# A change to a kernel

A Trainium2 kernel in raw Bass. Each change is traced through the code before it is run; then its result is given, and at the end why.

## The inputs

The reference program's inputs, by name, type and shape:

~~~text
x: float32 [8, 256, 512]
ctx_512: float32 [8, 256, 128]
L0_attn_W_qkv: float32 [512, 4096]
L0_attn_W_z: float32 [512, 2048]
L0_attn_W_b: float32 [512, 16]
L0_attn_W_a: float32 [512, 16]
L0_attn_conv_w: float32 [4096, 4]
L0_attn_dt_bias: float32 [16]
L0_attn_A_log: float32 [16]
L0_attn_norm_weight: float32 [128]
L0_attn_W_out: float32 [2048, 512]
L0_xattn_Wc: float32 [512, 512]
L0_xattn_bc: float32 [512]
L0_ffn_w_gate: float32 [2048, 512]
L0_ffn_w_up: float32 [2048, 512]
L0_ffn_w_down: float32 [512, 2048]
~~~

## The kernel

This version passes the check below. Parts that the changes do not touch are left out, as marked.

~~~python
from contextlib import ExitStack
import concourse.bass as bass
from concourse import mybir
F32 = mybir.dt.float32
F32R = mybir.dt.float32r
F16 = mybir.dt.float16
BF16 = mybir.dt.bfloat16
F8 = mybir.dt.float8e4
I32 = mybir.dt.int32
ALU = mybir.AluOpType
ACT = mybir.ActivationFunctionType
AX_X = mybir.AxisListType.X
P = 128
B, T, D = 8, 256, 512
KT = D // P
# ... lines 16 to 25 left out
def bcast(ap, dim, n):
    u = ap.unsqueeze(dim)
    shape = list(u.shape)
    shape[dim] = n
    return u.to_broadcast(shape)
# ... lines 31 to 37 left out
def prepare(nc, ctx, ident, neg_half, x, W_b, W_a, conv_w, dt_bias, A_log, norm_weight):
    sh = Shared()
    def keep(name, shape, dt):
        return ctx.enter_context(nc.sbuf_tensor(name, shape, dt))
# ... lines 42 to 55 left out
    with ExitStack() as st:
        def sb(name, shape, dt):
            return st.enter_context(nc.sbuf_tensor(name, shape, dt))
        def ps(name, shape, dt):
            return st.enter_context(nc.psum_tensor(name, shape, dt))
        def sem(name):
            return st.enter_context(nc.semaphore(name))
# ... lines 63 to 89 left out
        ps_t = [ps(f"ps_t{i}", [P, D], F32) for i in range(2)]
# ... lines 91 to 325 left out
def delta_rule(nc, sh, W_qkv, W_z, out_t):
    with ExitStack() as st:
        def sb(name, shape, dt):
            return st.enter_context(nc.sbuf_tensor(name, shape, dt))
        def sem(name):
            return st.enter_context(nc.semaphore(name))
# ... lines 332 to 400 left out
        r_split, diag_done, rk_ps, k_done = sem("r_split"), sem("diag_done"), sem("rk_ps"), sem("k_done")
        z_th_done, z_mul, z_done = sem("z_th_done"), sem("z_mul"), sem("z_done")
        gate_done = sem("gate_done")
        def two(name):
            return [sem(f"{name}{s}") for s in S]
# ... lines 406 to 448 left out
        with nc.Block() as block:
# ... lines 450 to 480 left out
            def _(pe):
                def project(n, g, p, first, last):
                    tok = bass.ds(N2 * p, N2)
                    for part in range(first, last):
                        j, k = part // KT, part % KT
                        if k == 0:
                            pe.wait_ge(w_lo_done, TILES * g + j + 1)
                            if j < 2:
                                pe.wait_ge(decay_done[j], n + 1)
                            elif j < 4:
                                pe.wait_ge(out_done[j - 2], n + 1)
                            else:
                                pe.wait_ge(proj_ev, TILES * n + j - 1)
                        cols = slice(P * j, P * j + P)
                        out = proj[j % 2][:, :]
                        pe.matmul(out, w_lo[:, k, cols], sh.xn_hi[:, k, tok], start=(k == 0), stop=False)
                        pe.matmul(out, w_hi[:, k, cols], sh.xn_lo[:, k, tok], start=False, stop=False)
                        product = pe.matmul(out, w_hi[:, k, cols], sh.xn_hi[:, k, tok], start=False, stop=(k == KT - 1))
                        if k == KT - 1:
                            product.then_inc(proj_ps, 1)
                def decay_sums(n):
                    pe.wait_ge(k_done, n + FIRST)
# ... lines 503 to 509 left out
                def scores(n):
                    pe.wait_ge(k_done, n + FIRST)
# ... lines 512 to 680 left out
            def _(act):
                def tile_copy(n, j):
# ... lines 683 to 691 left out
                    else:
                        act.wait_ge(z_done, n + 1 + FIRST)
                        act.activation(z_raw[:, j - 4, :], src, ACT.Copy).then_inc(proj_ev, 1)
                def split(g, j):
                    act.wait_ge(w_in[j % 2], 16 * (TILES // 2 * g + j // 2 + 1))
                    act.activation(w_hi[:, :, P * j:P * j + P], w_raw[j % 2][:, :, :], ACT.Copy).then_inc(w_hi_done, 1)
# ... lines 698 to 705 left out
                def step(n, project, next_g):
# ... lines 707 to 714 left out
                    for s in S:
                        act.wait_ge(kk_done[s], n + 1)
                        act.activation(kk_off[s][:, :], bank_a[s][:, 1, :], ACT.Copy).then_inc(kk_off_done[s], 1)
                    for s in S:
                        act.wait_ge(qk_done[s], n + 1)
                        act.activation(qk_off[s][:, :], bank_b[s][:, 1, :], ACT.Copy).then_inc(qk_off_done[s], 1)
                    if project:
                        tile_copy(n, 0)
                    for s in S:
                        act.wait_ge(t0_ps[s], n + 1)
                        act.activation(inv[s][:, :, :].rearrange("p (a h) c -> p a (h c)", a=2),
                                       bank_b[s][:, 0:2, :].bitcast(F16), ACT.Copy).then_inc(t_done[s], 1)
                    for s in S:
                        act.wait_ge(v_ps[s], n + 1)
                        act.activation(v_r[s][:, :, :], bank_a[s][:, 0:2, :], ACT.Copy)
                        act.activation(v[s][:, :, :], bank_a[s][:, :, :], ACT.Copy).then_inc(v_done[s], 1)
                    if project:
                        tile_copy(n, 1)
                    for l in range(LEVELS):
                        for s in S:
                            if l < LEVELS - 1:
                                act.wait_ge(t_ps[s], (LEVELS - 1) * n + l + 1)
                                act.activation(inv[s][:, :, :], bank_b[s][:, :, :], ACT.Copy).then_inc(t_done[s], 1)
                        for s in S:
                            act.wait_ge(x_ps[s], LEVELS * n + l + 1)
                            if l < LEVELS - 1:
                                act.activation(inv_t[s][:, :, :], bank_a[s][:, :, :], ACT.Copy).then_inc(x_done[s], 1)
                            else:
                                act.activation(inv_r[s][:, :, :], bank_a[s][:, :, :], ACT.Copy).then_inc(x_done[s], 1)
# ... lines 744 to 752 left out
                    def w_copy(k):
                        for s in S:
                            act.wait_ge(w_ps[s], 4 * n + 2 * k + 1)
                            act.activation(w[s][:, 2 * k:2 * k + 2, :], bank_c[s][:, 0:2, :],
                                           ACT.Copy).then_inc(w0_done[s], 1)
# ... lines 758 to 764 left out
                    for s in S:
                        act.wait_ge(v2_done[s], n + 1)
                        act.activation(v_r[s][:, :, :], v[s][:, 2:4, :], ACT.Copy).then_inc(vr_done[s], 1)
# ... lines 768 to 777 left out
                    for s in S:
                        act.wait_ge(o_ps[s], 2 * n + 1)
                        act.activation(o[s][:, 0:2, :], bank_a[s][:, 0:2, :], ACT.Copy).then_inc(o0_done[s], 1)
# ... lines 781 to 792 left out
            def _(dve):
# ... lines 794 to 807 left out
                def split(j, count):
                    dve.wait_ge(w_hi_done, count)
                    cols = slice(P * j, P * j + P)
                    dve.tensor_tensor(w_lo[:, :, cols], w_raw[j % 2][:, :, :], w_hi[:, :, cols].bitcast(F32),
                                      ALU.subtract).then_inc(w_lo_done, 1)
# ... lines 813 to 817 left out
                def variances(n):
                    for s in S:
                        dve.wait_ge(oss_done[s], n + 1)
                        dve.wait_ge(gate_done, 4 * n + 1)
                        dve.tensor_tensor(o_var[s][:, :].rearrange("p (k e) -> p k e", k=2),
                                          o_ss[s][:, :].rearrange("p (k e) -> p k e", k=2),
                                          bcast(q_last[:, 1, 2 * s:2 * s + 2], 2, 2), ALU.mult).then_inc(ovar[s], 1)
# ... lines 825 to 846 left out
                def step(n, project, next_g):
# ... lines 848 to 859 left out
                    def start(s):
                        dve.wait_ge(level_done[s], LEVELS * n + 1)
                        dve.tensor_tensor(inv_t[s][:, :, :], ident4, a_level[s][:, 0, :, :],
                                          ALU.subtract).then_inc(x0_done[s], 1)
# ... lines 864 to 882 left out
                    for l in range(LEVELS):
                        for s in S:
                            dve.wait_ge(r_ps[s], LEVELS * n + l + 1)
                            dve.tensor_tensor(i_less_r[s][:, :, :], ident4, bank_c[s][:, :, :],
                                              ALU.subtract).then_inc(r_done[s], 1)
# ... lines 888 to 902 left out
                    def take_residual(k):
                        for s in S:
                            dve.wait_ge(aw_ps[s], 2 * n + k + 1)
                            dve.tensor_tensor(resid[s][:, 0:2, :], v[s][:, 2 * k:2 * k + 2, :], bank_b[s][:, 0:2, :],
                                              ALU.subtract).then_inc(res_done[s], 1)
# ... lines 908 to 941 left out
                    if project:
                        dve.wait_ge(rk_ps, n + 1 + FIRST)
                        dve.wait_ge(silu_done, 3 * n + 3)
                        dve.tensor_tensor(k_unit[:, :], qkv[:, 1, :], proj[0][:, :], ALU.mult).then_inc(k_done, 1)
# ... lines 946 to 952 left out
                    for s in S:
                        dve.wait_ge(o_ps[s], 2 * n + 2)
                        dve.wait_ge(off_done[s], n + 1)
                        dve.tensor_tensor(o[s][:, 2:4, :], bank_c[s][:, 0:2, :], o_off[s][:, :, :],
                                          ALU.subtract).then_inc(o1_done[s], 1)
# ... lines 958 to 977 left out
            def _(pool):
                def normalise(n):
# ... lines 980 to 982 left out
                    for s in S:
                        pool.wait_ge(opow[s], n + 1)
                        pool.tensor_tensor(o_scale[s][:, :].rearrange("p (k e) -> p k e", k=2),
                                           o_pow[s][:, :].rearrange("p (k e) -> p k e", k=2),
                                           bcast(q_last[:, 0, 2 * s:2 * s + 2], 2, 2), ALU.mult).then_inc(oscale[s], 1)
# ... lines 988 to 997 left out
                def step(n, project):
# ... lines 999 to 1012 left out
                    if project:
# ... lines 1014 to 1023 left out
                        pool.tensor_tensor(r_lo[:, :], r_norm[:, 4:8], r_hi[:, :].bitcast(F32), ALU.subtract).then_inc(r_split, 1)
# ... lines 1025 to 1036 left out
def attend(nc, ident, neg_half, x, ctx_in, out_t, W_out, Wc, bc, w_gate, w_up, w_down, x2_dram, xq_dram, wq_dram):
    HEADS, GROUPS, HD = 16, 4, 32
    PER = HEADS // GROUPS
    SCALE = float(HD) ** -0.5
    KO = HV
    KE = KO // 2
    U = range(2)
    E = range(2)
    QB = 32
# ... lines 1046 to 1049 left out
    with ExitStack() as st:
        def sb(name, shape, dt):
            return st.enter_context(nc.sbuf_tensor(name, shape, dt))
        def sem(name):
            return st.enter_context(nc.semaphore(name))
        def two(name):
            return [sem(f"{name}{u}") for u in U]
        wo_hi = sb("wo_hi", [P, KO, D], F32R)
        wo_lo = sb("wo_lo", [P, KO, D], F32R)
        wc_hi = sb("wc_hi", [P, KT, D], F32R)
        wc_lo = sb("wc_lo", [P, KT, D], F32R)
        bc_row = sb("bc_row", [P, D], F32)
# ... lines 1062 to 1068 stand in the diff
        x_in = [sb(f"x_in{u}", [P, D], F32) for u in U]
        x1 = [sb(f"x1_{u}", [P, D], F32) for u in U]
# ... lines 1071 to 1077 stand in the diff
        rstd = [sb(f"rstd1_{u}", [P, 1], F32) for u in U]
        neg_max = [sb(f"neg_max{u}", [P, PER], F32) for u in U]
        shift = [sb(f"shift{u}", [P, PER], F32) for u in U]
        sums = [sb(f"sums{u}", [P, PER], F32) for u in U]
        r_sums = [sb(f"r_sums{u}", [P, PER], F32) for u in U]
        probs = [sb(f"probs{u}", [P, PER, T], F32) for u in U]
        probs_t = [sb(f"probs_t{u}", [P, 2, PER, P], F32) for u in U]
        mix_hi = [sb(f"mix_hi{u}", [P, KT, P], F32R) for u in U]
        mix_lo = [sb(f"mix_lo{u}", [P, KT, P], F32R) for u in U]
        q_stats = [sb(f"q_stats{u}", [P, 6], F32) for u in U]
# ... lines 1088 to 1094 stand in the diff
        wq_raw = [sb(f"wq_raw{i}", [P, D], F32) for i in range(RAW)]
        wq_y = [sb(f"wq_y{i}", [P, D], F32) for i in range(2)]
        wq_step = sb("wq_step", [P, D], F32)
        wq_t = sb("wq_t", [P, D], F32)
        wq_q = [sb(f"wq_q{i}", [P, D], BF16) for i in range(2)]
# ... lines 1100 to 1106 stand in the diff
        ps_s = [[st.enter_context(nc.psum_tensor(f"ps_s{u}{i}", [P, 2 * T], F32)) for i in range(2)] for u in U]
        ps_v = [st.enter_context(nc.psum_tensor(f"ps_v{u}", [P, KT, P], F32)) for u in U]
        ps_y = st.enter_context(nc.psum_tensor("ps_y", [P, D], F32))
        ps_t = st.enter_context(nc.psum_tensor("ps_c", [P, D], F32))
        wo_in = [sem(f"wo_in{i}") for i in range(4)]
# ... lines 1112 to 1123 stand in the diff
                                                                two("pt0_done"), two("pt1_done"), two("pv_ps"))
        mhi_done, mlo_done, c_ps, x2_done, x2_dma = (two("mhi_done"), two("mlo_done"), two("c_ps"), two("x2_done"),
                                                     two("x2_dma"))
        q_var_done, q_rstd_done, xm_done, x_blocks, xy_done, x8_done, xq_done, xq_dma = (
            two("q_var_done"), two("q_rstd_done"), two("xm_done"), two("x_blocks"), two("xy_done"), two("x8_done"),
            two("xq_done"), two("xq_dma"))
        wq_in, wq_dma = [sem(f"wq_in{i}") for i in range(RAW)], two("wq_dma")
        wq_blocks, wq_scaled, wq_steps, wq_round, wq_done = (sem("wq_blocks"), sem("wq_scaled"), sem("wq_steps"),
                                                             sem("wq_round"), sem("wq_done"))
        def by_block(ap):
            return ap.rearrange("p (n q) -> p n q", q=QB)
        def last_tile(b, c, u):
            return (b, c, 0) if u else (b, c - 1, 1) if c else (b - 1, GROUPS - 1, 1)
        o_by_batch = out_t.rearrange("n s d c -> (n s) d c")[4:, :, :].rearrange("(g b) d (e t) -> b e d g t", b=B, e=2)
        with nc.Block() as block:
            @block.sync
            def _(sp):
# ... lines 1141 to 1149 left out
                def load_context(b):
                    sp.wait_ge(rep_done, b)
                    sp.dma_start(ctx_k[:, :, :], ctx_in[bass.ds(b, 1), :, :].rearrange("a (k t) c -> t (a k) c", t=P)
                                 ).then_inc(ctx_k_in, 16)
                def load_values(b):
                    for u in U:
                        sp.wait_ge(pv_ps[u], GROUPS * b)
                    sp.dma_start(ctx_v[:, :, :], ctx_in[bass.ds(b, 1), :, :].rearrange("a (k t) c -> t (a k) c", t=P)
                                 ).then_inc(ctx_v_in, 16)
                def load_chunk(b, i):
# ... lines 1160 to 1162 left out
                    if i < 4:
                        rows = (w_gate, w_up)[i // 2].rearrange("(n p) d -> n p d", p=P)
# ... lines 1165 to 1174 left out
                def store_tokens(b, u):
                    sp.wait_ge(x2_done[u], b + 1)
                    sp.dma_start(x2_dram[bass.ds(2 * b + u, 1), :, :].rearrange("a p d -> (a p) d"),
                                 x2[u][:, :]).then_inc(x2_dma[u], 16)
# ... lines 1179 to 1227 left out
                for u in U:
                    sp.dma_start(wc_raw[u], Wc.rearrange("(u o p) c -> u p o c", p=P, o=2)[u]).then_inc(wc_in, 16)
                sp.dma_start(bc_row[:, :], bc.partition_broadcast(P)).then_inc(wc_in, 16)
# ... lines 1231 to 1258 left out
            def _(pe):
                PIECES = 4 * KE // 2
                def project(b, first, last):
                    for piece in range(first, last):
                        u, e, i = piece // KE, piece // (KE // 2) % 2, piece % (KE // 2)
                        if isinstance(b, int) and b == 0 and e == 0:
                            pe.wait_ge(wo_lo_done, 2 * i + 2)
                        if i == 0:
                            pe.wait_ge(o_lo_done[e], 2 * b + u + 1)
                            if e == 0:
                                pe.wait_ge(x1_done[1 - u], b + u)
                        for g in (2 * i, 2 * i + 1):
                            k = 2 * g + e
                            begin, end = e == 0 and g == 0, e == 1 and g == KE - 1
                            pe.matmul(ps_y[:, :], o_lo[e][:, g, :], wo_hi[:, k, :], start=begin, stop=False)
                            pe.matmul(ps_y[:, :], o_hi[e][:, g, :], wo_lo[:, k, :], start=False, stop=False)
                            product = pe.matmul(ps_y[:, :], o_hi[e][:, g, :], wo_hi[:, k, :], start=False, stop=end)
                        if i == KE // 2 - 1:
                            product.then_inc(y_ps[u] if e else o_used, 1)
                def queries(b, u):
                    pe.wait_ge(xn_done[u], b + 1)
                    pe.wait_ge(*((q_done[0], b + 1) if u else (k_done, 2 * b + 1)))
                    for c in range(KT):
                        last = pe.transpose(ps_t[:, P * c:P * c + P], xn[u][:, P * c:P * c + P], ident[:, :])
                    last.then_inc(t_ps[u], 1)
                def keys(b, half):
                    if half == 0:
                        pe.wait_ge(rep_done, b + 1)
                        pe.wait_ge(x2_done[1], max(b - 1, 0) if isinstance(b, int) else b - 1)
                    else:
                        pe.wait_ge(q_done[1], b + 1)
                    for i in range(2):
                        for k in range(2):
                            rows = k_rep[:, k, 2 * half + i, :, :].rearrange("p j d -> p (j d)")
                            last = pe.transpose(ps_t[:, T * i + P * k:T * i + P * k + P], rows, ident[:, :])
                    last.then_inc(k_ps, 1)
                def scores(b, c, u):
                    if c in (0, 2):
                        pe.wait_ge(k_done, 2 * b + 1 + c // 2)
                    if c == 0:
# ... lines 1299 to 1307 stand in the diff
                    for k in range(2):
                        for j in range(PER):
                            last = pe.transpose(ps_s[u][k][:, P * j:P * j + P], probs[u][:, j, P * k:P * k + P], ident[:, :])
                    last.then_inc(pt_ps[u], 1)
                def mix(b, c, u):
                    if c == 0:
                        pe.wait_ge(mlo_done[u], b)
                        pe.wait_ge(ctx_v_in, 16 * (b + 1))
                    for k in range(2):
                        pe.wait_ge((pt0_done, pt1_done)[k][u], GROUPS * b + c + 1)
                        for j in range(PER):
                            last = pe.matmul(ps_v[u][HD * j:HD * j + HD, c, :], ctx_v[:, k, HD * c:HD * c + HD],
                                             probs_t[u][:, k, j, :], start=(k == 0), stop=(k == 1))
                    last.then_inc(pv_ps[u], 1)
                def combine(b, u):
# ... lines 1323 to 1325 left out
                    if u == 0:
                        pe.wait_ge(k_done, min(2 * b + 4, 2 * B) if isinstance(b, int) else 2 * b + 4)
                    else:
                        pe.wait_ge(x2_done[0], b + 1)
                    for k in range(KT):
                        pe.matmul(ps_t[:, :], mix_lo[u][:, k, :], wc_hi[:, k, :], start=(k == 0), stop=False)
                        pe.matmul(ps_t[:, :], mix_hi[u][:, k, :], wc_lo[:, k, :], start=False, stop=False)
                        last = pe.matmul(ps_t[:, :], mix_hi[u][:, k, :], wc_hi[:, k, :], start=False, stop=(k == KT - 1))
                    last.then_inc(c_ps[u], 1)
                AHEAD = KE // 2
                def step(b, before, after, further):
                    done = AHEAD
                    for c in range(GROUPS):
                        for u in U:
                            scores(b, c, u)
                            if (c, u) == (0, 0):
                                if before:
                                    queries(b, 1)
                                else:
                                    project(1, 0, AHEAD)
                            if before or c + u:
                                turn_probs(*last_tile(b, c, u))
                            for piece in range(done, done + (2, 1, 1, 3, 2, 3, 2, 2)[2 * c + u]):
                                done += 1
                                if piece < PIECES and after:
                                    project(b + 1, piece, piece + 1)
                                elif piece >= PIECES and further:
                                    project(b + 2, piece - PIECES, piece - PIECES + 1)
                            if before or c + u:
                                mix(*last_tile(b, c, u))
                            if before:
                                if (c, u) == (0, 0):
                                    keys(b, 1)
                                if (c, u) in ((0, 1), (1, 0)):
                                    combine(b - 1, c)
                            if after:
                                if (c, u) == (2, 0):
                                    keys(b + 1, 0)
                                if (c, u) == (3, 0):
                                    queries(b + 1, 0)
                project(0, 0, PIECES // 2)
                pe.wait_ge(wc_in, 48)
                for o in range(KT):
                    if o >= 1:
                        pe.wait_ge(wc_t_done, o)
                    for c in range(KT):
                        last = pe.transpose(ps_t[:, P * c:P * c + P], wc_raw[o // 2][:, o % 2, P * c:P * c + P], ident[:, :])
# ... lines 1373 to 1379 stand in the diff
                keys(0, 1)
                step(0, False, True, True)
# ... lines 1382 to 1386 left out
                turn_probs(B - 1, GROUPS - 1, 1)
                mix(B - 1, GROUPS - 1, 1)
# ... lines 1389 to 1391 left out
            def _(act):
                def split(b, u, e):
                    act.wait_ge(o_in[e], 16 * (2 * b + u + 1))
                    act.wait_ge(*((y_ps[1 - u], b + u) if e else (o_used, 2 * b + u)))
                    act.activation(o_hi[e][:, :, :], o_raw[e][:, :, :], ACT.Copy).then_inc(o_hi_done[e], 1)
                def repeat_keys(b):
                    act.wait_ge(ctx_k_in, 16 * (b + 1))
                    act.wait_ge(k_ps, 2 * b)
                    for k in range(2):
                        last = act.activation(k_rep[:, k, :, :, :],
                                              bcast(ctx_k[:, k, :].rearrange("p (c d) -> p c d", c=GROUPS), 2, PER), ACT.Copy)
                    last.then_inc(rep_done, 1)
# ... lines 1404 to 1420 stand in the diff
                    for j in range(PER):
                        last = act.activation(probs[u][:, j, :], ps_s[u][j // 2][:, T * (j % 2):T * (j % 2) + T], ACT.Exp,
                                              bias=shift[u][:, j:j + 1], scale=SCALE, accum_out=sums[u][:, j:j + 1])
                    last.then_inc(exp_done[u], 1)
                def normalise(b, c, u):
                    act.wait_ge(rs_done[u], GROUPS * b + c + 1)
                    for j in range(PER):
                        last = act.activation(probs[u][:, j, :], probs[u][:, j, :], ACT.Copy, scale=r_sums[u][:, j:j + 1])
                    last.then_inc(norm_done[u], 1)
                def turned(b, c, u):
                    act.wait_ge(pt_ps[u], GROUPS * b + c + 1)
                    act.wait_ge(pv_ps[u], GROUPS * b + c)
                    act.activation(probs_t[u][:, 0, :, :].rearrange("p j s -> p (j s)"), ps_s[u][0][:, :],
                                   ACT.Copy).then_inc(pt0_done[u], 1)
                def mixed(b, u):
                    act.wait_ge(pv_ps[u], GROUPS * (b + 1))
                    act.wait_ge(c_ps[u], b)
                    act.activation(mix_hi[u][:, :, :], ps_v[u][:, :, :], ACT.Copy).then_inc(mhi_done[u], 1)
# ... lines 1439 to 1466 left out
                for i in range(WP):
                    act.wait_ge(wo_in[i % 4], 16 * (i // 4 + 1))
                    act.activation(wo_hi[:, 2 * i:2 * i + 2, :], wo_raw[i % 4], ACT.Copy).then_inc(wo_hi_done, 1)
# ... lines 1470 to 1474 left out
                for o in range(KT):
# ... lines 1476 to 1480 left out
                    act.activation(turned_rows, ps_t[:, :].rearrange("p (k t) -> p k t", k=KT), ACT.Copy).then_inc(wc_t_done, 1)
                    act.wait_ge(wc_t_done, o + 1)
                    act.activation(wc_hi[:, :, cols], turned_rows, ACT.Copy).then_inc(wc_hi_done, 1)
# ... lines 1484 to 1497 left out
                turned(B - 1, GROUPS - 1, 1)
# ... lines 1499 to 1501 left out
            def _(dve):
                def split(b, u, e):
# ... lines 1504 to 1509 stand in the diff
                    dve.wait_ge(x1b_done[u], b)
                    dve.tensor_tensor(x1[u][:, :], x_in[u][:, :], ps_y[:, :], ALU.add).then_inc(x1_done[u], 1)
# ... lines 1512 to 1523 left out
                def maxima(b, c, u):
                    dve.wait_ge(s_ps[u], GROUPS * b + c + 1)
# ... lines 1526 to 1529 left out
                    dve.wait_ge(max_done[u], GROUPS * b + c + 1)
                    dve.wait_ge(exp_done[u], GROUPS * b + c)
                    dve.tensor_scalar(shift[u][:, :], neg_max[u][:, :], SCALE, None, ALU.mult).then_inc(shift_done[u], 1)
                def reciprocals(b, c, u):
                    dve.wait_ge(exp_done[u], GROUPS * b + c + 1)
                    dve.wait_ge(norm_done[u], GROUPS * b + c)
                    dve.reciprocal(r_sums[u][:, :], sums[u][:, :]).then_inc(rs_done[u], 1)
                def turned(b, c, u):
                    dve.wait_ge(pt_ps[u], GROUPS * b + c + 1)
                    dve.wait_ge(pv_ps[u], GROUPS * b + c)
                    dve.tensor_copy(probs_t[u][:, 1, :, :].rearrange("p j s -> p (j s)"),
                                    ps_s[u][1][:, :]).then_inc(pt1_done[u], 1)
                def mixed(b, u):
                    dve.wait_ge(mhi_done[u], b + 1)
                    dve.tensor_tensor(mix_lo[u][:, :, :], ps_v[u][:, :, :], mix_hi[u][:, :, :].bitcast(F32),
                                      ALU.subtract).then_inc(mlo_done[u], 1)
                def finish(b, u):
# ... lines 1547 to 1549 left out
                    dve.tensor_tensor(x2[u][:, :], ps_t[:, :], x1b[u][:, :], ALU.add).then_inc(x2_done[u], 1)
                def token_variance(b, u):
                    dve.wait_ge(x2_done[u], b + 1)
                    dve.bn_stats(q_stats[u][:, :], x2[u][:, :])
                    dve.drain()
                    dve.bn_aggr(q_moments[u][:, :], q_stats[u][:, :])
                    dve.drain()
                    dve.tensor_scalar(q_var[u][:, :], q_moments[u][:, 1:2], LN_EPS, None, ALU.add).then_inc(q_var_done[u], 1)
# ... lines 1558 to 1569 stand in the diff
                        dve.tensor_scalar(x_pow[u][:, :].bitcast(I32), x_max[u][:, :].bitcast(I32), EXP, None,
                                          ALU.bitwise_and).then_inc(x_blocks[u], 1)
                    for u in U:
# ... lines 1573 to 1575 left out
                                          ALU.mult).then_inc(x_blocks[u], 1)
                    for u in U:
                        dve.wait_ge(x_blocks[u], 4 * b + 3)
# ... lines 1579 to 1587 stand in the diff
                    rounds = not scales or not isinstance(b, int) or 6 * b + i > 0
                    if scales:
                        n = CHUNKS * b + i
                        raw = wq_raw[i % RAW]
                        dve.wait_ge(wq_in[i % RAW], 16 * (CHUNKS // RAW * b + i // RAW + 1))
                        dve.tensor_reduce(wq_max[:, :], by_block(raw[:, :]), AX_X, ALU.max,
# ... lines 1594 to 1622 left out
                def step(b, before, after, further):
                    for c in range(GROUPS):
                        for u in U:
                            if before and (c, u) in ((1, 0), (1, 1)):
# ... lines 1627 to 1635 stand in the diff
                                split(b + 1, 1, u)
                            if after and (c, u) == (3, 1):
                                layernorm(b + 1, 1)
# ... lines 1639 to 1644 stand in the diff
                                chunk(b, (0, 1, 2, None, 3, None, 4, 5)[2 * c + u])
                            if after and (c, u) == (2, 0):
                                layernorm(b + 1, 0)
                            if before:
                                if (c, u) == (1, 1):
                                    for tile in U:
                                        token_variance(b - 1, tile)
                                if (c, u) == (2, 0):
# ... lines 1653 to 1658 stand in the diff
                for i in range(WP):
                    dve.wait_ge(wo_hi_done, i + 1)
                    part = slice(2 * i, 2 * i + 2)
                    dve.tensor_tensor(wo_lo[:, part, :], wo_raw[i % 4], wo_hi[:, part, :].bitcast(F32),
                                      ALU.subtract).then_inc(wo_lo_done, 1)
                    if i == 3:
                        split(0, 0, 1)
                split(0, 1, 0)
                residual(0, 0)
                variance(0, 0)
                for o in range(KT):
                    dve.wait_ge(wc_hi_done, o + 1)
                    cols = slice(P * o, P * o + P)
                    dve.tensor_tensor(wc_lo[:, :, cols], wc_t[o % 2][:, :].rearrange("p (k t) -> p k t", k=KT),
                                      wc_hi[:, :, cols].bitcast(F32), ALU.subtract).then_inc(wc_done, 1)
                    if o == 1:
                        split(0, 1, 1)
                residual(0, 1)
# ... lines 1677 to 1684 stand in the diff
                    step(b, True, True, True)
                step(B - 2, True, True, False)
                step(B - 1, True, False, False)
                turned(B - 1, GROUPS - 1, 1)
# ... lines 1689 to 1693 left out
                    token_variance(B - 1, u)
                token_norms(B - 1)
                token_scales(B - 1)
# ... lines 1697 to 1703 stand in the diff
                def bias(b, u):
                    pool.wait_ge(x1_done[u], b + 1)
                    pool.wait_ge(x2_done[u], b)
                    pool.tensor_tensor(x1b[u][:, :], x1[u][:, :], bc_row[:, :], ALU.add).then_inc(x1b_done[u], 1)
                def token_rstd(b, u):
                    pool.wait_ge(q_var_done[u], b + 1)
                    pool.tensor_tensor(q_rstd[u][:, :], q_var[u][:, :], neg_half[:, 0:1], ALU.pow).then_inc(q_rstd_done[u], 1)
# ... lines 1711 to 1720 stand in the diff
                def chunk(b, i):
                    scales = b is not None
                    n = CHUNKS * b + i if scales else B * CHUNKS
                    if scales:
# ... lines 1725 to 1727 left out
                        pool.tensor_tensor(by_block(wq_y[i % 2][:, :]), by_block(wq_raw[i % RAW][:, :]),
                                           bcast(wq_inv[i % 2][:, :], 2, QB), ALU.mult).then_inc(wq_scaled, 1)
                    if not scales or not isinstance(b, int) or n > 0:
# ... lines 1731 to 1736 left out
                        pool.tensor_tensor(wq_t[:, :], wq_t[:, :], wq_step[:, :], ALU.subtract).then_inc(wq_round, 1)
# ... lines 1738 to 1768 left out
                pool.wait_ge(wc_in, 48)
# ... lines 1770 to 1781 left out
def feed_forward(nc, ident_f32, x2_dram, xq_dram, wq_dram, out):
    I = 4 * D
    QB = 32
# ... lines 1785 to 1790 left out
    U = range(2)
    with ExitStack() as st:
        def sb(name, shape, dt):
            return st.enter_context(nc.sbuf_tensor(name, shape, dt))
        def sem(name):
            return st.enter_context(nc.semaphore(name))
        def two(name):
            return [sem(f"{name}{u}") for u in U]
# ... lines 1799 to 1803 left out
        x2 = [sb(f"x2f_{u}", [P, D], F32) for u in U]
# ... lines 1805 to 1819 left out
        id_done = sem("id_done")
        wgu_in, wd_in = [sem(f"wgu_in{i}") for i in range(B)], [sem(f"wd_in{i}") for i in range(B)]
        wt_ps, wt_done = two("wt_ps"), two("wt_done")
        xq_in, x2_in, y_dma = two("xqf_in"), two("x2f_in"), two("y_dma")
        xq_ps, xqt_done = sem("xq_ps"), sem("xqt_done")
        g_ps, silu_done, in_done = sem("g_ps"), sem("gsilu_done"), sem("in_done")
        i_blocks, i8_done, iq_done = sem("i_blocks"), [two(f"i8_done{u}") for u in U], sem("iq_done")
        iq_ps, iqt_done = two("iq_ps"), two("iqt_done")
        d_ps, y_done = sem("dn_ps"), sem("y_done")
        def by_block(ap):
            return ap.rearrange("p (n q) -> p n q", q=QB)
# ... lines 1831 to 1845 left out
        with nc.Block() as block:
# ... lines 1847 to 1953 left out
            def _(act):
                def tokens(m, u):
# ... lines 1956 to 1959 left out
                    act.activation(xq_t[u][:, :, :], ps_x[:, :, :], ACT.Copy).then_inc(xqt_done, 1)
# ... lines 1961 to 1966 left out
                def turned(m, u, h):
# ... lines 1968 to 1971 left out
                    act.activation(iq_t[u][:, HALF * h:HALF * h + HALF, :], ps_q[h][:, :, :], ACT.Copy).then_inc(iqt_done[h], 1)
                def slot(m, u, this, last, following):
# ... lines 1974 to 1985 left out
                    if isinstance(m, int) and 2 * m + u == 0:
                        for b in range(0, B, 2):
                            act.wait_ge(wt_ps[0], B + b // 2 + 1)
                            act.activation(down_t[:, 2 * b:2 * b + 2, :],
                                           ps_q[0][:, :, :].rearrange("p (k r) c -> p k (r c)", k=2),
                                           ACT.Copy).then_inc(wt_done[0], 1)
# ... lines 1992 to 1996 left out
            def _(dve):
# ... lines 1998 to 2002 left out
                def quantise(m, u, h):
                    n = 2 * m + u
                    i = 2 * n + h
                    half = inter[u][:, I // 2 * h:I // 2 * h + I // 2]
# ... lines 2007 to 2009 left out
                    dve.tensor_reduce(i_max[:, :], by_block(half), AX_X, ALU.max, apply_absolute_value=True).then_inc(i_blocks, 1)
# ... lines 2011 to 2024 left out
                def residual(m, u):
# ... lines 2026 to 2029 left out
                    dve.tensor_tensor(y[u][:, :], ps_d[:, :], x2[u][:, :], ALU.add).then_inc(y_done, 1)
# ... lines 2031 to 2052 left out
            def _(pool):
                pool.tensor_copy(ident[:, :], ident_f32[:, :]).then_inc(id_done, 1)
                def slot(m, u, this, last, following):
                    if this:
                        for h in range(2):
                            pool.wait_ge(id_done, 1)
                            pool.wait_ge(i8_done[u][h], m + 1)
                            half = slice(I // 2 * h, I // 2 * h + I // 2)
# ... lines 2061 to 2099 left out
~~~

## The check

Each version is built for the chip and then run in the instruction-level simulator with its race detector on. The run must end, and the outputs must be finite and agree with the reference within bounds. A version can fail by a data race, a semaphore race, a deadlock, NaN or inf, wrong values, a read of memory that it has not written, or a refusal by the build. The simulator fills memory that was never written with NaN and refuses most reads of bytes that still belong to an earlier tile. The race detector takes semaphore waits and drains, with what follows from them, as order. Queue order serves between TensorE's matmuls and transposes, except in the row-tile case below; on another engine it does not order a compute instruction's write after an earlier compute instruction's read, whatever the distance. It also counts as data races, when nothing orders them, two engines on one PSUM bank and 32-partition quadrant, reads included; two matmuls from different row tiles of one tiling mode into one bank and quadrant; and two Pool instructions in which different Q7 cores both read or both write the same 16 partitions, the cores being counted from each operand's start partition. A wait on an engine's compute instruction covers its earlier compute instructions. Most reads of SBUF or PSUM bytes last written under another tensor's name are refused, padding included.

## Change 1, to the kernel above

~~~diff
--- before.py
+++ after.py
@@ -1062,7 +1062,7 @@
         ctx_k = sb("ctx_k", [P, 2, P], F32)
         ctx_v = sb("ctx_v", [P, 2, P], F32)
         k_rep = sb("k_rep", [P, 2, GROUPS, PER, HD], F32)
-        k_blocks = sb("k_blocks", [P, GROUPS, PER, T], F32)
+        k_t = sb("k_t", [P, 2, GROUPS, T], F32R)
         o_raw = [sb(f"o_raw{e}", [P, KE, P], F32) for e in E]
         o_hi = [sb(f"o_hi{e}", [P, KE, P], F32R) for e in E]
         o_lo = [sb(f"o_lo{e}", [P, KE, P], F32R) for e in E]
@@ -1071,7 +1071,8 @@
         x1b = [sb(f"x1b_{u}", [P, D], F32) for u in U]
         x2 = [sb(f"x2_{u}", [P, D], F32) for u in U]
         xn = [sb(f"xn1_{u}", [P, D], F32) for u in U]
-        q_t = [sb(f"q_t{u}", [P, KT, P], F32) for u in U]
+        q_hi = [sb(f"q_hi{u}", [P, KT, P], F32R) for u in U]
+        q_lo = [sb(f"q_lo{u}", [P, KT, P], F32R) for u in U]
         stats = [sb(f"stats1_{u}", [P, 6], F32) for u in U]
         moments = [sb(f"moments1_{u}", [P, 2], F32) for u in U]
         var_eps = [sb(f"var_eps1_{u}", [P, 1], F32) for u in U]
@@ -1088,7 +1089,8 @@
         q_moments = [sb(f"q_moments{u}", [P, 2], F32) for u in U]
         q_var = [sb(f"q_var{u}", [P, 1], F32) for u in U]
         q_rstd = [sb(f"q_rstd{u}", [P, 1], F32) for u in U]
-        xm = [sb(f"xm{u}", [P, D], F32) for u in U]
+        xm_both = sb("xm", [P, 2, D], F32)
+        xm = [xm_both[:, u, :] for u in U]
         x_max, x_pow, x_inv, x_scale = ([sb(f"{n}{u}", [P, NB], F32) for u in U] for n in ("x_max", "x_pow", "x_inv", "x_scale"))
         x_8 = [sb(f"x_8{u}", [P, D], F8) for u in U]
         x_q = [sb(f"x_q{u}", [P, D], BF16) for u in U]
@@ -1100,7 +1102,7 @@
         wq_max, wq_pow = sb("wq_max", [P, NB], F32), sb("wq_pow", [P, NB], F32)
         wq_inv, wq_scale = ([sb(f"{n}{i}", [P, NB], F32) for i in range(2)] for n in ("wq_inv", "wq_scale"))
         wo_raw = ([probs[u][:, :, :].rearrange("p (o j) t -> p o (j t)", o=2) for u in U]
-                  + [sb("wo_raw", [P, 2, D], F32)[:, :, :], k_rep[:, :, :, :, :].rearrange("p k c j d -> p k (c j d)")])
+                  + [xm_both[:, :, :], k_rep[:, :, :, :, :].rearrange("p k c j d -> p k (c j d)")])
         WP = KO // 2
         wc_raw = [probs_t[u][:, :, :, :].rearrange("p o j t -> p o (j t)") for u in U]
         wc_t = x2
@@ -1112,12 +1114,13 @@
         wo_hi_done, wo_lo_done = sem("wo_hi_done"), sem("wo_lo_done")
         wc_in, wc_ps, wc_t_done, wc_hi_done, wc_done = (sem("wc_in"), sem("wc_ps"), sem("wc_t_done"), sem("wc_hi_done"),
                                                         sem("wc_done"))
-        k_zero, ctx_k_in, ctx_v_in, rep_done, k_ps, k_done = (sem("k_zero"), sem("ctx_k_in"), sem("ctx_v_in"),
-                                                              sem("rep_done"), sem("k_ps"), sem("k_done"))
+        ctx_k_in, ctx_v_in, rep_done, k_ps, k_hi_done, k_done = (sem("ctx_k_in"), sem("ctx_v_in"), sem("rep_done"),
+                                                                 sem("k_ps"), sem("k_hi_done"), sem("k_done"))
         o_in, o_hi_done, o_lo_done, o_used = two("o_in"), two("o_hi_done"), two("o_lo_done"), sem("o_used")
         x_dma, y_ps = two("x_dma"), two("y_ps")
         x1_done, x1b_done, stat, var_done, rstd_done, xn_done = (two("x1_done"), two("x1b_done"), two("stat1_"), two("var1_"),
                                                                  two("rstd1_done"), two("xn1_done"))
+        q_hi_done = two("q_hi_done")
         t_ps, q_done, s_ps, max_done, shift_done, exp_done = (two("t1_ps"), two("q_done"), two("s_ps"), two("max_done"),
                                                               two("shift_done"), two("exp_done"))
         rs_done, norm_done, pt_ps, pt0_done, pt1_done, pv_ps = (two("rs_done"), two("norm_done"), two("pt_ps"),
@@ -1299,9 +1302,12 @@
                         pe.wait_ge(q_done[u], b + 1)
                     pe.wait_ge(pt0_done[u], GROUPS * b + c)
                     pe.wait_ge(pt1_done[u], GROUPS * b + c)
-                    for i in range(2):
-                        last = pe.matmul(ps_s[u][i][:, :], q_t[u][:, c, :], k_blocks[:, c, 2 * i:2 * i + 2, :],
-                                         start=True, stop=True)
+                    for j in range(PER):
+                        rows = slice(HD * j, HD * j + HD)
+                        out = ps_s[u][j // 2][:, T * (j % 2):T * (j % 2) + T]
+                        pe.matmul(out, q_lo[u][rows, c, :], k_t[rows, 0, c, :], start=True, stop=False)
+                        pe.matmul(out, q_hi[u][rows, c, :], k_t[rows, 1, c, :], start=False, stop=False)
+                        last = pe.matmul(out, q_hi[u][rows, c, :], k_t[rows, 0, c, :], start=False, stop=True)
                     last.then_inc(s_ps[u], 1)
                 def turn_probs(b, c, u):
                     pe.wait_ge(norm_done[u], GROUPS * b + c + 1)
@@ -1373,7 +1379,6 @@
                     last.then_inc(wc_ps, 1)
                     project(0, PIECES // 2 + 2 * o, PIECES // 2 + 2 * o + 2)
                 pe.wait_ge(wc_t_done, KT)
-                pe.wait_ge(k_zero, 1)
                 keys(0, 0)
                 for u in U:
                     queries(0, u)
@@ -1404,17 +1409,14 @@
                 def queries(b, u):
                     act.wait_ge(t_ps[u], b + 1)
                     act.wait_ge(s_ps[u], GROUPS * b)
-                    act.activation(q_t[u][:, :, :], ps_t[:, :].rearrange("p (k t) -> p k t", k=KT),
-                                   ACT.Copy).then_inc(q_done[u], 1)
+                    act.activation(q_hi[u][:, :, :], ps_t[:, :].rearrange("p (k t) -> p k t", k=KT),
+                                   ACT.Copy).then_inc(q_hi_done[u], 1)
                 def keys(b, half):
                     act.wait_ge(k_ps, 2 * b + half + 1)
                     if not isinstance(b, int) or b:
                         act.wait_ge(s_ps[1], GROUPS * b - 2 + 2 * half)
-                    for j in range(PER):
-                        rows = slice(HD * j, HD * j + HD)
-                        last = act.activation(k_blocks[rows, 2 * half:2 * half + 2, j, :],
-                                              ps_t[rows, :].rearrange("p (c t) -> p c t", c=2), ACT.Copy)
-                    last.then_inc(k_done, 1)
+                    act.activation(k_t[:, 0, 2 * half:2 * half + 2, :], ps_t[:, :].rearrange("p (c t) -> p c t", c=2),
+                                   ACT.Copy).then_inc(k_hi_done, 1)
                 def weigh(b, c, u):
                     act.wait_ge(shift_done[u], GROUPS * b + c + 1)
                     act.wait_ge(pt_ps[u], GROUPS * b + c)
@@ -1504,6 +1506,15 @@
                     dve.wait_ge(o_hi_done[e], 2 * b + u + 1)
                     dve.tensor_tensor(o_lo[e][:, :, :], o_raw[e][:, :, :], o_hi[e][:, :, :].bitcast(F32),
                                       ALU.subtract).then_inc(o_lo_done[e], 1)
+                def queries(b, u):
+                    dve.wait_ge(q_hi_done[u], b + 1)
+                    dve.tensor_tensor(q_lo[u][:, :, :], ps_t[:, :].rearrange("p (k t) -> p k t", k=KT),
+                                      q_hi[u][:, :, :].bitcast(F32), ALU.subtract).then_inc(q_done[u], 1)
+                def keys(b, half):
+                    dve.wait_ge(k_hi_done, 2 * b + half + 1)
+                    groups = slice(2 * half, 2 * half + 2)
+                    dve.tensor_tensor(k_t[:, 1, groups, :], ps_t[:, :].rearrange("p (c t) -> p c t", c=2),
+                                      k_t[:, 0, groups, :].bitcast(F32), ALU.subtract).then_inc(k_done, 1)
                 def residual(b, u):
                     dve.wait_ge(y_ps[u], b + 1)
                     dve.wait_ge(x_dma[u], 16 * (b + 1))
@@ -1558,12 +1569,12 @@
                 def token_norms(b):
                     for u in U:
                         dve.wait_ge(q_rstd_done[u], b + 1)
-                        dve.tensor_scalar(xm[u][:, :], x2[u][:, :], q_moments[u][:, 0:1], q_rstd[u][:, 0:1], ALU.subtract,
+                        dve.tensor_scalar(xm[u], x2[u][:, :], q_moments[u][:, 0:1], q_rstd[u][:, 0:1], ALU.subtract,
                                           ALU.mult).then_inc(xm_done[u], 1)
                 def token_scales(b):
                     for u in U:
                         dve.wait_ge(xm_done[u], b + 1)
-                        dve.tensor_reduce(x_max[u][:, :], by_block(xm[u][:, :]), AX_X, ALU.max,
+                        dve.tensor_reduce(x_max[u][:, :], by_block(xm[u]), AX_X, ALU.max,
                                           apply_absolute_value=True).then_inc(x_blocks[u], 1)
                     for u in U:
                         dve.wait_ge(x_blocks[u], 4 * b + 1)
@@ -1579,9 +1590,9 @@
                         dve.reciprocal(x_inv[u][:, :], x_scale[u][:, :]).then_inc(x_blocks[u], 1)
                 def token_rounds(b):
                     for u in U:
-                        dve.wait_ge(k_zero, 1)
+                        dve.wait_ge(wc_in, 48)
                         dve.wait_ge(xy_done[u], b + 1)
-                        dve.tensor_scalar(x_8[u][:, :], xm[u][:, :], 7.5 / 64, -7.5 / 64, ALU.min, ALU.max,
+                        dve.tensor_scalar(x_8[u][:, :], xm[u], 7.5 / 64, -7.5 / 64, ALU.min, ALU.max,
                                           saturate=False).then_inc(x8_done[u], 1)
                 def chunk(b, i):
                     scales = b is not None
@@ -1627,9 +1638,13 @@
                                 finish(b - 1, u)
                             if after and (c, u) in ((1, 1), (3, 0)):
                                 residual(b + 1, 1 - u)
+                            if before and (c, u) == (0, 1):
+                                keys(b, 1)
                             maxima(b, c, u)
                             if before or c + u:
                                 turned(*last_tile(b, c, u))
+                            if after and (c, u) == (3, 1):
+                                queries(b + 1, 0)
                             if before and (c, u) in ((0, 1), (1, 0)):
                                 mixed(b - 1, c)
                             if after and (c, u) in ((1, 0), (1, 1)):
@@ -1639,6 +1654,8 @@
                             if further and (c, u) in ((2, 1), (3, 1)):
                                 split(b + 2, 0, c - 2)
                             reciprocals(b, c, u)
+                            if before and (c, u) == (0, 0):
+                                queries(b, 1)
                             if after and (c, u) in ((1, 1), (3, 0)):
                                 variance(b + 1, 1 - u)
                             if (c, u) not in ((1, 1), (2, 1)):
@@ -1653,6 +1670,9 @@
                                     token_norms(b - 1)
                                 if (c, u) == (2, 1):
                                     token_scales(b - 1)
+                            if after and (c, u) == (2, 1):
+                                keys(b + 1, 0)
+                            if before:
                                 if (c, u) == (3, 0):
                                     token_rounds(b - 1)
                 split(0, 0, 0)
@@ -1677,8 +1697,12 @@
                 variance(0, 1)
                 for u in U:
                     layernorm(0, u)
-                for e in E:
-                    split(1, 0, e)
+                split(1, 0, 0)
+                keys(0, 0)
+                for u in U:
+                    queries(0, u)
+                keys(0, 1)
+                split(1, 0, 1)
                 step(0, False, True, True)
                 step(1, True, True, True)
                 with dve.Fori(2, B - 2) as b:
@@ -1697,7 +1721,6 @@
                 token_rounds(B - 1)
             @block.gpsimd
             def _(pool):
-                pool.memset(k_blocks[:, :, :, :], 0.0).then_inc(k_zero, 1)
                 def scale(b, u):
                     pool.wait_ge(var_done[u], b + 1)
                     pool.tensor_tensor(rstd[u][:, :], var_eps[u][:, :], neg_half[:, 0:1], ALU.pow).then_inc(rstd_done[u], 1)
@@ -1711,10 +1734,10 @@
                 def scale_tokens(b, u):
                     pool.wait_ge(x_blocks[u], 4 * b + 4)
                     pool.wait_ge(xq_dma[u], 16 * b)
-                    pool.tensor_tensor(by_block(xm[u][:, :]), by_block(xm[u][:, :]), bcast(x_inv[u][:, :], 2, QB),
+                    pool.tensor_tensor(by_block(xm[u]), by_block(xm[u]), bcast(x_inv[u][:, :], 2, QB),
                                        ALU.mult).then_inc(xy_done[u], 1)
                 def quantise_tokens(b, u):
-                    pool.wait_ge(k_zero, 1)
+                    pool.wait_ge(wc_in, 48)
                     pool.wait_ge(x8_done[u], b + 1)
                     pool.tensor_tensor(by_block(x_q[u][:, :]), by_block(x_8[u][:, :]), bcast(x_scale[u][:, :], 2, QB),
                                        ALU.mult).then_inc(xq_done[u], 1)
~~~

### Trace

1. The hunks in order.
- `k_blocks` (F32, block layout) becomes `k_t` [128, 2, 4, 256] F32R, hi at index 0 and lo at index 1.
- `q_t[u]` becomes `q_hi[u]` and `q_lo[u]`, F32R.
- `xm[u]` become views of one tensor `xm_both`.
- `wo_raw[2]` becomes `xm_both` instead of its own tensor.
- Semaphore `k_zero` goes; `k_hi_done` and `q_hi_done[u]` are added.
- PE `scores`: two matmuls over 128 rows become twelve over 32-row slices into `ps_s[u][j // 2]`.
- PE prologue drops the `k_zero` wait.
- ACT `queries` and `keys` copy `ps_t` into the hi parts and raise `q_hi_done` and `k_hi_done`.
- DVE gains `queries` and `keys`, which write the lo parts and raise `q_done` and `k_done`.
- `token_norms`, `token_scales`, `token_rounds` and `scale_tokens` use the views; two `k_zero` waits become `wait_ge(wc_in, 48)`.
- DVE `step` and prologue get the new calls; Pool loses the memset.

2. Space. `k_blocks` took 4·4·256·4 = 16 KiB per partition, and `k_t` takes 2·4·256·4 = 8 KiB. The q tensors grow from 4 KiB to 8 KiB, and `wo_raw` (4 KiB) goes. The total falls by 8 KiB.

3. Banks of the score outputs. `ps_s[u][i]` is [128, 512] F32, 2 KiB per partition, which is one bank. With HD = 32 and T = 256:
- j = 0: rows 0:32, `ps_s[u][0]`, columns 0:256.
- j = 1: rows 32:64, `ps_s[u][0]`, columns 256:512.
- j = 2: rows 64:96, `ps_s[u][1]`, columns 0:256.
- j = 3: rows 96:128, `ps_s[u][1]`, columns 256:512.
The stationary operand `q_lo[u][rows, c, :]` is [32, 128], so every output covers 128 partitions, all four quadrants.

4. Are these different row tiles? The Trainium skill, page "TensorE: Matmul & The Clock Gate", states that the row of the tile position comes from the start partition of `lhsT` and `rhs`, at 0, 32, 64 or 96, and that matmuls in distinct row groups run concurrently. So j = 0 is row tile 0 and j = 1 is row tile 32. Both have K = 32 and M = 128, the same tiling mode. All four start partitions are on the legal list.

5. Is anything placed between j = 0 and j = 1? The waits of `scores` (`k_done`, `q_done[u]`, `pt0_done[u]`, `pt1_done[u]`) all stand before `for j in range(PER)`. The only increment is `last.then_inc(s_ps[u], 1)` after j = 3. The last matmul of j = 0, `pe.matmul(out, q_hi[u][rows, c, :], k_t[rows, 0, c, :], start=False, stop=True)`, is directly followed by the first matmul of j = 1 into the same bank. Only queue order connects them, and the check does not accept it across row tiles. The Trainium skill, page "PSUM — Partial Sum Buffer", says different row tiles may not access one bank at the same time, that software has to synchronise them, and that disjoint columns of a bank and quadrant still collide. This is a bank conflict in `ps_s[0][0]` at `scores(0, 0, 0)`. It repeats for j = 2 and j = 3 in `ps_s[u][1]`, on every call through b = 7, c = 3, u = 1. The pair j = 1, j = 2 uses different banks and is clean.

6. Written-bits. The `start=True` of j = 1 clears the bits of the whole bank, after the group of j = 0 has issued its last matmul. The data of columns 0:256 stay, and nothing accumulates there afterwards, so in program order the values are right.

7. Is the first `scores` call reached? PE prologue: `keys(0, 0)` raises `k_ps` to 1, ACT copies and raises `k_hi_done` to 1, DVE `keys(0, 0)` raises `k_done` to 1. PE `queries(0, 0)` waits for `k_done` 1, and DVE `queries(0, 0)` gives `q_done[0]` = 1, which PE `queries(0, 1)` waits for. PE `keys(0, 1)` waits for `q_done[1]` 1. DVE runs the same order: `keys(0, 0)`, `queries(0, 0)`, `queries(0, 1)`, `keys(0, 1)`. Both `layernorm(0, u)` calls, which feed `xn_done`, come earlier. `split(1, 0, 0)` precedes them and needs `o_hi_done[0]` 3; ACT's split waits for `o_used` 2, which `project(0, ...)` raises before the keys. The ACT prologue order (lines 1484 to 1497) is left out. On the printed lines `scores(0, 0, 0)` has `k_done` 1, `q_done[0]` 1 and `pt0_done`, `pt1_done` at 0, so it runs.

8. Two readers of `ps_t`. ACT reads it, then DVE reads it after `dve.wait_ge(q_hi_done[u], b + 1)` or `dve.wait_ge(k_hi_done, 2 * b + half + 1)`, so the reads never overlap. The next PE writer waits on `k_done` or `q_done`, now raised by DVE, the last reader. `combine` for u = 0 waits on `k_done` 2b + 4; for b − 1 = 0 that is 4, given by DVE `keys(1, 1)` at (0, 1). PE `queries(b + 1, 0)` waits for 2b + 3, given at (2, 1). Each DVE instruction has one PSUM input.

9. Overwrites of the lo parts. ACT `queries` waits for `s_ps[u]` 4b, all scores of batch b − 1, and DVE follows through `q_hi_done`. ACT `keys(b + 1, 0)` waits for `s_ps[1]` 4b + 2, which covers c = 0 and 1 of both u on PE, exactly the groups 0:2 being replaced. For half 1 the value 4b covers groups 2:4 of batch b − 1. ACT's next hi write follows PE's scores, which waited on DVE's `q_done` and `k_done`, so DVE's read of the hi part is finished.

10. First writes. Every byte of `k_t` that `scores` reads is written: groups 0:2 by half 0, groups 2:4 by half 1, waited for at c = 0 and c = 2. No zero block remains, so the memset and its PE wait have no other purpose.

11. Cycles in `step`. DVE `keys(b, 1)` stands before `maxima(b, 0, 1)`; PE issues `keys(b, 1)` at (0, 0) after `mix(b − 1, 3, 1)`, whose `turned` DVE runs at (0, 0). PE `scores(b, 0, 1)` needs `q_done[1]` b + 1, which DVE raises at (0, 0) after `reciprocals`. The ACT `step` order (lines 1439 to 1466) is left out, so a cycle through ACT cannot be traced, and any such point lies after the first scores.

12. `xm_both` as `wo_raw[2]`. DVE's last `wo_raw` read comes in the prologue. The first `xm` write is in `token_norms(0)`, behind `q_rstd_done`, which descends through `x2_done` and `y_ps` from PE's `wo_lo_done` waits. DMA, ACT and DVE all use the name `xm`. `wc_in` reaches 48 from three DMAs, and 48 is the full count.

13. Weighing. The diff shows no operand that a stated hardware rule forbids: F32R writes by ACT and DVE and the bitcast reads have the same form as `mix_hi` and `mix_lo`. Whether an F32R matmul may use a 32-row tile, the Trainium skill does not say, so a refusal stays possible but unshown. The row-tile conflict of step 5 is certain on every schedule and arises at the first `scores` call. The forecast is a data race on `ps_s[0][0]` between the matmuls of j = 0 and j = 1.

Verdict before the run: it fails with a data race (chance of passing: 5 in 100).

### Result

The version failed with a data race.

~~~text
PsumBankConflict: PSUM bank conflict (core 0): PE WRITE(ps_s00) and the earlier PE WRITE(ps_s00) both use PSUM bank 0, partitions 0-31, and nothing orders them: the earlier instruction is PE instruction #9757 and engine PE is only synchronized with PE instructions through #9750. PSUM collision: two Tensor Engine matmuls from different row tiles (stationary operands at SBUF partitions 0 and 32, tiling mode 32x128) write the same PSUM bank quadrant (partitions 0-127 and 0-127) without ordering. The PE array runs different row tiles of one tiling mode concurrently; on trn2 this is NRT error 1004 (PSUM_COLLISION) at 4 or more fp32 columns per matmul and silently wrong sums at 1-2 columns.
Prior Instruction I-3821 :  PE Matmult out=[dt.float32@ps_s00_set:[[512, 128], [1, 256]]] in=[dt.float32r@k_t_set:[[2048, 32], [1, 256]], dt.float32r@q_hi0_set:[[512, 32], [1, 128]]] start_tensor_calc=False stop_tensor_calc=True tile_size=(32, 128) tile_position=(0, 0) 
Current Instruction I-3822 :  PE Matmult out=[dt.float32@ps_s00_set+256:[[512, 128], [1, 256]]] in=[dt.float32r@k_t_set+65536:[[2048, 32], [1, 256]], dt.float32r@q_lo0_set+16384:[[512, 32], [1, 128]]] start_tensor_calc=True stop_tensor_calc=False tile_size=(32, 128) tile_position=(32, 0) 
~~~

## Trying a fix

Step 5 found this fault. I-3821 is the last matmul of j = 0 and I-3822 the first of j = 1: row tiles 0 and 32, one bank, `ps_s00`, columns 0 and 256. PE is synchronized only through #9750, short of #9757, so a completion wait must separate them.

~~~diff
--- before.py
+++ after.py
@@ -1121,5 +1121,5 @@
         x1_done, x1b_done, stat, var_done, rstd_done, xn_done = (two("x1_done"), two("x1b_done"), two("stat1_"), two("var1_"),
                                                                  two("rstd1_done"), two("xn1_done"))
-        q_hi_done = two("q_hi_done")
+        q_hi_done, row_ps = two("q_hi_done"), two("row_ps")
         t_ps, q_done, s_ps, max_done, shift_done, exp_done = (two("t1_ps"), two("q_done"), two("s_ps"), two("max_done"),
                                                               two("shift_done"), two("exp_done"))
@@ -1303,5 +1303,7 @@
                     pe.wait_ge(pt0_done[u], GROUPS * b + c)
                     pe.wait_ge(pt1_done[u], GROUPS * b + c)
-                    for j in range(PER):
+                    for j in (0, 2, 1, 3):
+                        if j == 1:
+                            pe.wait_ge(row_ps[u], GROUPS * b + c + 1)
                         rows = slice(HD * j, HD * j + HD)
                         out = ps_s[u][j // 2][:, T * (j % 2):T * (j % 2) + T]
@@ -1309,4 +1311,6 @@
                         pe.matmul(out, q_hi[u][rows, c, :], k_t[rows, 1, c, :], start=False, stop=False)
                         last = pe.matmul(out, q_hi[u][rows, c, :], k_t[rows, 0, c, :], start=False, stop=True)
+                        if j == 2:
+                            last.then_inc(row_ps[u], 1)
                     last.then_inc(s_ps[u], 1)
                 def turn_probs(b, c, u):
~~~

Order 0, 2, 1, 3 alternates the banks, and the one wait before j = 1 covers j = 0 and j = 2, so both banks are free of the earlier row tile. Each call adds one increment, giving `GROUPS * b + c + 1`; the producer is already queued, so no cycle arises. Two more semaphores are needed. A second fault in the left-out ACT order or in the `xm` sharing remains the main risk, judged moderate. Chance of passing: 80 in 100.

The patched version passed the check.

The run confirms that one completion wait per call orders heads 1 and 3 after heads 0 and 2, and no further fault showed; the patched version was not run on a chip. The patch cures the fault and keeps the change. Its wait also orders head 1 after head 2 and head 3 after head 0, pairs that use different banks and need no order.

## Why change 1 failed

The rule comes from the Trainium skill, page "PSUM — Partial Sum Buffer": accesses from different row tiles to one bank must be synchronised by software. In the passing kernel, two 128-row matmuls over zero-padded `k_blocks` wrote one bank each, from a single row tile, so no such pair existed.

A chip would be harmed: with 256 columns per matmul, the message and that page give error 1004 (not run on a chip).

The trace in hindsight. Step 5 decided it, on the banks of step 3 and the row tiles of step 4. The doubt of step 13 is settled for the build: F32R matmuls with `tile_size=(32, 128)` were accepted. Steps 7 and 11 rested on left-out ACT lines. The failing run reached the `scores` matmuls, which settles step 7. The patched version leaves the DVE and ACT lines and the order of calls in the PE `step` unchanged and runs to the end with one wait more per call, so no cycle of the kind step 11 left open appeared. Step 12 relied on the DMA into `wo_raw`, which is not printed; the passing run raised nothing there.

To carry over. When a 128-row matmul is split into 32-row slices, list each slice's row tile and PSUM bank. Two slices from different row tiles that write one bank and quadrant need a wait for the earlier matmul's completion, for example on a semaphore that it raises, even at disjoint columns.
